# A change to a kernel

A Trainium2 kernel in raw Bass. Each change is traced through the code before it is run; then its result is given, and at the end why.

## The inputs

From the reference program:

~~~python
kernel_name = 'mk_decoder_preln_d1_seqx_r4_4fdc66'
~~~

The reference program's inputs, by name, type and shape:

~~~text
x: float32 [16, 256, 256]
ctx_1024: float32 [16, 77, 256]
L0_attn_W: float32 [256, 768]
L0_xattn_Wq: float32 [256, 256]
L0_xattn_bq: float32 [256]
L0_xattn_Wk: float32 [256, 256]
L0_xattn_bk: float32 [256]
L0_xattn_Wv: float32 [256, 256]
L0_xattn_bv: float32 [256]
L0_ffn_Wfc_s: float32 [256, 1024]
L0_ffn_bfc_s: float32 [1024]
L0_ffn_Wproj_s: float32 [1024, 256]
L0_ffn_bproj_s: float32 [256]
L0_ffn_Wr: float32 [256, 8]
L0_ffn_Wfc: float32 [8, 256, 1024]
L0_ffn_bfc: float32 [8, 1024]
L0_ffn_Wproj: float32 [8, 1024, 256]
L0_ffn_bproj: float32 [8, 256]
~~~

## The kernel

This version passes the check below. Parts that the changes do not touch are left out, as marked.

~~~python
from contextlib import ExitStack
import concourse.bass as bass
from concourse import mybir
F32 = mybir.dt.float32
F16 = mybir.dt.float16
I32 = mybir.dt.int32
U32 = mybir.dt.uint32
ALU = mybir.AluOpType
ACT = mybir.ActivationFunctionType
AX = mybir.AxisListType
ds = bass.ds
P = 128
LN_EPS = 1e-5
ATTN_EPS = 1e-6
W_SCALE = 256.0
# ... lines 16 to 21 stand in the diff
    B, S, D = x.shape
    CK = ctx_in.shape[1]
    E, _, H = fc.shape
    T = B * S
    TB = S // P
    TILES = T // P
    DK = D // P
    FC = H // P
# ... lines 30 to 33 left out
    ROW = D + E + 1
    HALVES = 2 * (E + 1)
    SCALE = float(D) ** -0.5 / (A_SCALE * A_SCALE)
# ... lines 37 to 48 left out
    with ExitStack() as stack:
        def sb(name, shape, dt):
            return stack.enter_context(nc.sbuf_tensor(name, shape, dt))
# ... lines 52 to 56 left out
        w2 = sb("w2_parts", [P, HALVES * 2048], F16)
        rows = sb("rows", [P, TILES, ROW], F32)
        rows16 = rows[:, :, :].bitcast(F16)
        rows_i = rows[:, :, :].bitcast(I32)
        stage1 = sb("stage_w1", [P, 1024], F32)
        stage2 = sb("stage_w2", [P, 4, 256], F32)
        ident = sb("ident", [P, P], F32)
        earlier = sb("earlier", [P, P], F16)
        ones16 = sb("ones16", [P, P], F16)
        NB1 = (E + 1) * FC
        bias_cols = sb("bias_columns", [P, NB1 + 2 * DK], F32)
        bq = bias_cols[:, NB1:NB1 + DK]
        bk = bias_cols[:, NB1 + DK:NB1 + 2 * DK]
        stats = sb("stats", [P, 3, TB, 6], F32)
        mv = sb("mean_var", [P, 3, TB, 2], F32)
        var_eps = sb("var_eps", [P, 3 * TB], F32)
# ... lines 73 to 89 stand in the diff
        FW = MW * TB + 512 + 1024 + 512 + 1024 + 1024 + 256
        fbuf = sb("expert_buffers", [P, FW], F32)
        at = [0]
        def cut(n):
            at[0] += n
            return fbuf[:, at[0] - n:at[0]]
        x2blk = cut(512).rearrange("p (t n) -> p t n", t=TB)
        xT = [cut(512).bitcast(F16).rearrange("p (l k n) -> p l k n", k=DK, l=2) for _ in range(2)]
        g32 = [cut(256) for _ in range(2)]
        gs = [cut(256).bitcast(F16).rearrange("p (l n) -> p l n", l=2) for _ in range(4)]
# ... lines 100 to 102 left out
        gate = [sb(f"gate{i}", [P, TB], F32) for i in range(2)]
        token = [sb(f"token{i}", [P, TB], I32) for i in range(SLOTS)]
        def words(w, first, halves):
            return w[:, first * 2048:(first + halves) * 2048].bitcast(F32)
        store = w2[:, 8 * 2048:16 * 2048].rearrange("p (b t l k n) -> p b t l k n", b=B, t=TB, l=2, k=DK)
        regions = [[words(w1, 12, 4), 0, 4096], [words(w1, 4, 4), 0, 4096], [words(w2, 4, 4), 0, 4096],
                   [words(w2, 0, 4), 0, 4096], [words(w1, 0, 4), 0, 4096]]
        def lend(n, pattern=None, **dims):
            for r in regions:
                if r[2] - r[1] >= n:
                    r[1] += n
                    ap = r[0][:, r[1] - n:r[1]]
# ... lines 115 to 122 stand in the diff
        halves16 = [h.bitcast(F16).rearrange("p (t l n) -> p t l n", t=TB, l=2) for h in halves32]
        xnT = [lend(DK * S).bitcast(F16).rearrange("p (t l k n) -> p t l k n", t=TB, l=2, k=DK) for _ in range(2)]
        expk = lend(TB * D, "p (t n) -> p t n", t=TB)
        expq = lend(DK * S, "p (k n) -> p k n", k=DK)
        kfeat = lend(TB * D, "p (t n) -> p t n", t=TB)
        qfeatT = lend(DK * S, "p (k n) -> p k n", k=DK)
# ... lines 129 to 135 stand in the diff
        fold_cols = lend(2 * DK + 1)
        v2 = lend(D)
        bv = lend(D)
        prob = lend(TB * CK, "p (t n) -> p t n", t=TB)
        probT = lend(S)
        wr = lend(DK * E, "p (k n) -> p k n", k=DK)
        wr16 = lend(DK * E).bitcast(F16).rearrange("p (k l n) -> p k l n", k=DK, l=2)
        pad_row = lend(ROW)
        bias_rows = lend(P)
        wq = xn[1]
        wkT, wqT = halves32[1].rearrange("p (k n) -> p k n", k=DK), xn[2]
        key_bias = fold_cols[:, 0:DK]
        row_cols = fold_cols[:, DK:2 * DK]
        row_bias = fold_cols[:, 2 * DK:2 * DK + 1]
# ... lines 150 to 152 left out
        def scratch(n):
            route[0][1] += n
            return scratch_words[:, route[0][1] - n:route[0][1]]
        TE = TILES * E
        def te(ap):
            return ap.rearrange("p (t e) -> p t e", e=E)
# ... lines 159 to 166 stand in the diff
        g1 = scratch(TILES)
        g2 = scratch(TILES)
        totals = scratch(TE).rearrange("p (e t) -> p e t", e=E)
        keep = scratch(TE).rearrange("p (e t) -> p e t", e=E)
        upto = scratch(TE).rearrange("p (e t) -> p e t", e=E)
        base = scratch(TE).rearrange("p (e t) -> p e t", e=E)
        place = te(scratch(TE))
        chosen = te(scratch(TE))
        dest_f = scratch(2 * TILES).rearrange("p (j t) -> p j t", j=2)
        nblk_i = scratch(E).bitcast(I32)
        nblk_i2 = scratch(E).bitcast(I32)
        nblk = scratch(E)
        ones_e = scratch(E)
        blk_end = scratch(E)
        first_row = scratch(E)
        past = scratch(NRT * E).rearrange("p (n e) -> p n e", e=E)
        iota_blk = scratch(NRT)
        iota_blk_i = scratch(NRT).bitcast(I32)
        blk_f = scratch(NRT)
        bank0 = pb("bank0", [P, 512])
        bank_kv = pb("bank_kv", [P, 2, 512])
        bank3 = pb("bank3", [P, 512])
        bank_st = pb("bank_st", [P, 2, 512])
# ... lines 190 to 203 stand in the diff
        biasT_ps = bank0[:, 0:NB1 + 2 * DK]
        count_ps = bank6[:, :].rearrange("p (j n) -> p j n", j=2)
        hid = [bank_st[:, c, :] for c in range(2)]
        ysum = [bank_kv[:, c, :].rearrange("p (t n) -> p t n", t=TB) for c in range(2)]
        s = {}
        for name in ("proj_loaded0 proj_loaded1 proj_hi proj_lo const_loaded x_loaded ctx_loaded w1_loaded w2_loaded "
# ... lines 210 to 221 stand in the diff
                     "y_stored0 y_stored1 y_added").split():
            s[name] = sem(name)
        block = stack.enter_context(nc.Block())
        def live(b):
            return not isinstance(b, int) or 0 <= b < B
        def got(eng, name, b):
            eng.wait_ge(s[name], b + 1)
        def got_if(eng, name, b):
            if isinstance(b, int):
                b = min(b, B - 1)
                if b < 0:
                    return
            eng.wait_ge(s[name], b + 1)
        def apart(eng):
            eng.wait_ge(s["ones_set"], 1)
# ... lines 237 to 261 left out
        def _(sp):
            def load(dst, src):
                sp.dma_start(dst, src).then_inc(s["const_loaded"], 16)
            sp.dma_start(rows[:, 0:TB, 0:D], tiles_of(x_rows, 0)).then_inc(s["x_loaded"], 16)
# ... lines 266 to 279 left out
            def load_half(half, before):
# ... lines 281 to 283 left out
                sp.wait_ge(s["w1_lo"], before)
                sp.dma_start(stage1[:, :], a).then_inc(s["w1_loaded"], 16)
                sp.wait_ge(s["w2_lo"], before)
# ... lines 287 to 292 left out
            def step(i):
# ... lines 294 to 310 left out
                if (isinstance(b, int) and 1 <= b < B) or not isinstance(b, int):
                    sp.wait_ge(s["x_loaded"], b * 16)
                    sp.dma_start(rows[:, ds(b * TB, TB), 0:D], tiles_of(x_rows, b)).then_inc(s["x_loaded"], 16)
# ... lines 314 to 319 left out
                if live(i - 1):
                    b = i - 1
                    sp.wait_ge(s["ctxT_done"], b)
                    sp.dma_start(ctx_sb[0:CK, :], ctx_in[ds(b, 1)].rearrange("b s d -> s (b d)"))\
                        .then_inc(s["ctx_loaded"], 16)
# ... lines 325 to 333 left out
            sp.wait_ge(s["logits_done"], B)
            sp.wait_ge(s["pads_stored"], PAD_STEPS * 16)
            def load_b2(G, e):
                sp.wait_ge(s["y_read"], G)
                src = bproj_s.rearrange("(a n) -> a n", a=1) if isinstance(e, int) else bproj[ds(e, 1)]
                sp.dma_start(b2blk, src.broadcast_to([P, D])).then_inc(s["b2_loaded"], 16)
# ... lines 340 to 342 left out
            def shared_block(G, parity):
                if isinstance(G, int) and G == 0:
                    sp.wait_ge(s["x2_stored"], B * 16)
# ... lines 346 to 355 left out
            sp.wait_ge(s["rows_sent"], 2 * TILES * 16)
# ... lines 357 to 359 left out
            def load_xT(n, parity):
                if not (isinstance(n, int) and n < 2):
                    sp.wait_ge(s["up_done"], FC * (n + (NSH - 1)))
                sp.dma_start_transpose(xT[parity].rearrange("p l k n -> p (l k) n"),
                                       rows16_dram[ds(n, 1)].rearrange("a r w -> (a r) w")).then_inc(s[f"xT_loaded{parity}"], 16)
# ... lines 365 to 381 left out
                        load_rows(2 * j + 4)
            load_xT(NRT - 1, (NRT - 1) % 2)
            load_b2(NRT - 2 + NSH, expert_of(NRT - 2))
# ... lines 385 to 390 stand in the diff
            pool.memset(earlier[:, :], 1.0).then_inc(s["pow_set"], 1)
            pool.wait_ge(s["pow_set"], 2)
            pool.affine_select(out=ident[:, :], in_=ident[:, :], compare_op=ALU.not_equal, fill=1.0,
                               base=0, pattern=[[-1, P]], channel_multiplier=1).then_inc(s["ident_set"], 1)
            pool.memset(pad_row.bitcast(I32)[:, ROW - 1:ROW], T).then_inc(s["pow_set"], 1)
            pool.wait_ge(s["pow_set"], 3)
            pool.affine_select(out=earlier[:, :], in_=earlier[:, :], compare_op=ALU.is_gt, fill=0.0,
                               base=0, pattern=[[1, P]], channel_multiplier=-1).then_inc(s["ident_set"], 1)
            def convert_lo(half, before):
                pool.wait_ge(s["w1_hi"], before + 1)
                pool.tensor_tensor(w1[:, ds(half * 2048 + 1024, 1024)], stage1[:, :], w1[:, ds(half * 2048, 1024)],
                                   ALU.subtract).then_inc(s["w1_lo"], 1)
            def step(i):
                if (half := half_of(i)) is not None:
                    convert_lo(half, half - 2 * E)
                if not isinstance(i, int) or i < B + LAG - 1:
                    pool.wait_ge(s["var_ready"], i + 3)
                    pool.tensor_tensor(rstd[:, :], var_eps[:, :], minus_half[:, :], ALU.pow)\
                        .then_inc(s["rstd_ready"], 1)
# ... lines 410 to 424 stand in the diff
                for j in range(2):
                    pool.indirect_dma_start(
                        out=rows_dram, out_offset=bass.IndirectOffsetOnAxis(ap=dest[:, j, t:t + 1].bitcast(U32), axis=0),
                        in_=rows[:, t, :], in_offset=None).then_inc(s["rows_sent"], 16)
            last_token = pool.to_reg(T - 1)
            def add_block(n, slot):
# ... lines 431 to 437 left out
                pool.tensor_tensor(carrier[:, :], minus_half[:, 0:1], minus_half[:, 0:1], ALU.add)\
                    .then_inc(s["carried"], 1)
                for t in range(TB):
                    pool.indirect_dma_start(
                        out=out_rows, out_offset=bass.IndirectOffsetOnAxis(ap=token[slot][:, t:t + 1].bitcast(U32), axis=0),
                        in_=ybuf[slot % 2][:, t, :], in_offset=None, bounds_check=last_token, oob_is_err=False,
                        compute_op=ALU.add).then_inc(s["y_added"], 16)
# ... lines 445 to 452 left out
        def _(act):
            def copy(dst, src, name):
                act.activation(dst, src, ACT.Copy).then_inc(s[name], 1)
            def convert_w1(half, before):
                act.wait_ge(s["w1_loaded"], (before + 1) * 16)
                act.activation(w1[:, ds(half * 2048, 1024)], stage1[:, :], ACT.Copy, scale=W_SCALE)
                act.activation(stage1[:, :], stage1[:, :], ACT.Copy, scale=W_SCALE).then_inc(s["w1_hi"], 1)
            def convert_w2(half, before):
                act.wait_ge(s["w2_loaded"], (before + 1) * 16)
                act.activation(w2[:, ds(half * 2048, 1024)], flat_stage[1], ACT.Copy, scale=W_SCALE)\
                    .then_inc(s["w2_hi"], 1)
            def high(n, b):
                got(act, f"xn{n + 1}_ready", b)
# ... lines 466 to 477 stand in the diff
                if live(i - 3):
                    b = i - 3
                    got(act, "smax_ready", b)
                    got_if(act, "pT_done", b - 1)
                    for t in range(TB):
                        op = act.activation(prob[:, t, :], sc_ps[:, t, :], ACT.Exp, bias=nbias[:, t:t + 1],
                                            scale=SCALE, accum_out=psum_p[:, t:t + 1])
                    op.then_inc(s["p_ready"], 1)
                if live(i - 4):
                    b = i - 4
                    got(act, "xn3_ready", b)
                    act.wait_ge(s["x2_stored"], (b + 1) * 16)
                    act.activation(rows16[:, ds(b * TB, TB), 0:D], xn[2], ACT.Copy, scale=A_SCALE)\
# ... lines 491 to 493 left out
                if live(i):
                    got(act, "kv_done", i)
                    got_if(act, "kfeat_ready", i - 1)
                    act.activation(expk, bank_kv[:, :, 0:D], ACT.Exp, scale=UNSCALE).then_inc(s["expk_ready"], 1)
                    got_if(act, "state_done", i - 1)
                    act.activation(kfeat, bank_kv[:, :, 0:D], ACT.Relu, scale=UNSCALE).then_inc(s["reluk_ready"], 1)
                    act.activation(vones[:, :, 0:D], bank_kv[:, :, D:2 * D], ACT.Copy, scale=UNSCALE)\
                        .then_inc(s["v_copied"], 1)
                if live(i - 3):
                    got(act, "pT_done", i - 3)
# ... lines 504 to 509 stand in the diff
                    got_if(act, "qfeat_ready", i - 1)
# ... lines 511 to 519 stand in the diff
                    act.wait_ge(s["wkT_done"], 1)
                    copy(wkT, wT_ps[0], "wkT_copied")
                    act.wait_ge(s["wqT_done"], 1)
                    copy(wqT, wT_ps[1], "wqT_copied")
# ... lines 524 to 533 stand in the diff
                        act.activation(key16[:, m, 0, :], k2T_ps[:, m, :], ACT.Identity, bias=key_bias[:, m:m + 1])
                    act.activation(row16[0:1, 0, :], row_ps[0:1, :], ACT.Identity, bias=row_bias[0:1, :])\
                        .then_inc(s["key_hi"], 1)
            high(0, 0)
            for k in range(DK):
                act.wait_ge(s[f"proj_loaded{k}"], 16)
                act.activation(proj16[:, k, 0, :], flat_stage[k][:, 0:3 * D], ACT.Copy, scale=W_SCALE)\
                    .then_inc(s["proj_hi"], 1)
            for i in range(-2, B + LAG + 1):
                step(i)
            act.wait_ge(s["route_step"], 1)
            act.activation(edlog, dlog, ACT.Exp).then_inc(s["exp_gate"], 1)
            def convert_last(half, w, stage, loaded, done):
                act.wait_ge(s[loaded], (HALVES - 2 * E + half + 1) * 16)
                act.activation(w[:, half * 2048:half * 2048 + 1024], stage, ACT.Copy, scale=W_SCALE).then_inc(s[done], 1)
            def body(G, parity, routed, before, at_start=False, slot=0, prior=None, nth=None):
                e = E
                if routed:
                    e = act.value_load(blk_expert[0:1, ds(G - NSH, 1)], min_val=0, max_val=E - 1)
                for f in range(FC):
                    got(act, "up_done", FC * G + f)
                    if not (isinstance(G, int) and FC * G + f < 2):
                        act.wait_ge(s["g_ready"], FC * G + (f - 1))
                    bias = bias_cols[:, ds(e * FC + f, 1)]
                    act.activation(g32[f % 2], hid[f % 2][:, 0:BLK], ACT.Gelu_apprx_tanh, bias=bias,
                                   scale=UNSCALE).then_inc(s["gelu_done"], 1)
                    if isinstance(G, int) and G < NSH:
                        if f == 2:
                            convert_last(G, w1, stage1[:, :], "w1_loaded", "w1_hi")
                        elif f == 4:
                            convert_last(G, w2, flat_stage[1], "w2_loaded", "w2_hi")
            act.wait_ge(s["logits_done"], B)
            stream(act, body)
# ... lines 567 to 572 stand in the diff
                    apart(dve)
                dve.wait_ge(s[name], count)
            def layer_norm(n, b):
                got_if(dve, f"hi{n + 1}_ready", b - 1)
                if n == 1 and isinstance(b, int) and b == 0:
                    dve.wait_ge(s["cols_done"], 1)
                for t in range(TB):
                    r = rows[:, ds(b * TB + t, 1), 0:D].rearrange("p a n -> p (a n)")
                    op = dve.tensor_scalar(xn[n][:, t, :], r, mv[:, n, t, 0:1],
                                           rstd[:, n * TB + t:n * TB + t + 1], ALU.subtract, ALU.mult)
                op.then_inc(s[f"xn{n + 1}_ready"], 1)
            def low(n, b):
                got(dve, f"hi{n + 1}_ready", b)
                dve.scalar_tensor_tensor(halves16[n][:, :, 1, :], xn[n], A_SCALE, halves16[n][:, :, 0, :],
                                         ALU.mult, ALU.subtract).then_inc(s[f"lo{n + 1}_ready"], 1)
            def split_w2(half, before):
# ... lines 589 to 601 stand in the diff
                    low(0, 0)
                    for k in range(DK):
                        dve.wait_ge(s["proj_hi"], k + 1)
                        op = dve.scalar_tensor_tensor(proj16[:, k, 1, :], flat_stage[k][:, 0:3 * D], W_SCALE,
                                                      proj16[:, k, 0, :], ALU.mult, ALU.subtract)
                    op.then_inc(s["proj_lo"], 1)
                if live(i - 3):
                    b = i - 3
                    got(dve, "scores_done", b)
                    got_if(dve, "p_ready", b - 1)
                    chain(dve.reduce_max(nmax[:, :], sc_ps, AX.X, negate=True), "smax_step", b + 1)
                    dve.tensor_scalar(nbias[:, :], nmax[:, :], SCALE, None, ALU.mult).then_inc(s["smax_ready"], 1)
                if live(i - 2):
                    low(1, i - 2)
                if live(i - 4):
                    b = i - 4
                    got(dve, "hi3_ready", b)
# ... lines 619 to 636 stand in the diff
                    got(dve, "reluk_ready", i)
                    dve.scalar_tensor_tensor(kfeat, expk, 1.0, kfeat, ALU.min, ALU.add).then_inc(s["kfeat_ready"], 1)
                if live(i + 1) and not (isinstance(i, int) and i == -1):
                    low(0, i + 1)
                if live(i - 3):
                    got(dve, "p_ready", i - 3)
                    dve.reciprocal(rinv[:, :], psum_p[:, :]).then_inc(s["rinv_ready"], 1)
                if live(i - 1):
                    b = i - 1
                    got(dve, "attn_done", b)
                    chain(dve.tensor_scalar(zden[:, :], bank_st[:, :, D], ATTN_EPS, None, ALU.add),
                          "z_step", 2 * b + 1)
                    chain(dve.reciprocal(zinv[:, :], zden[:, :]), "z_step", 2 * b + 2)
                    for t in range(TB):
                        r = rows[:, ds(b * TB + t, 1), 0:D].rearrange("p a n -> p (a n)")
                        op = dve.scalar_tensor_tensor(r, bank_st[:, t, 0:D], zinv[:, t:t + 1], r, ALU.mult, ALU.add)
                    op.then_inc(s["x1_ready"], 1)
                if live(i):
                    got(dve, "reluq_ready", i)
                    dve.scalar_tensor_tensor(qfeatT, expq, 1.0, qfeatT, ALU.min, ALU.add).then_inc(s["qfeat_ready"], 1)
# ... lines 657 to 665 left out
                if norms:
                    for n, b in norms:
# ... lines 668 to 670 left out
                        else:
                            got(dve, "x1_ready" if n == 1 else "x2_ready", b)
                        for t in range(TB):
                            r = rows[:, ds(b * TB + t, 1), 0:D].rearrange("p a n -> p (a n)")
                            op = dve.bn_stats(stats[:, n, t, :], r)
                    chain(op, "sums_step", i + 3, own=True)
                    for n, b in norms:
                        for t in range(TB):
                            op = dve.bn_aggr(mv[:, n, t, :], stats[:, n, t, :])
                    chain(op, "stats_step", i + 3)
                    dve.tensor_scalar(var_eps[:, :].rearrange("p (n t) -> p n t", n=3), mv[:, :, :, 1], LN_EPS, None,
                                      ALU.add).then_inc(s["var_ready"], 1)
                if live(i - 2):
                    b = i - 2
                    got(dve, "key_hi", b)
                    for m in range(DK):
                        dve.scalar_tensor_tensor(key16[:, m, 1, :], k2T_ps[:, m, :], key_bias[:, m:m + 1],
# ... lines 688 to 695 stand in the diff
            dve.memset(mv[:, :, :, :], 1.0)
            dve.memset(vones[:, :, D:D + 1], 1.0)
            dve.memset(sixteen, A_SCALE).then_inc(s["sixteen_set"], 1)
            dve.memset(ones16[:, :], 1.0).then_inc(s["ones_set"], 1)
            dve.wait_ge(s["ones_set"], 1)
            for i in range(-2, B + LAG + 1):
                step(i)
            def then(op):
                route_count[0] += 1
# ... lines 705 to 718 stand in the diff
                if part == 0:
                    dve.wait_ge(s["exp_gate"], 1)
                    then(dve.tensor_scalar(gden, edlog, 1.0, None, ALU.add))
                    then(dve.reciprocal(g1, gden))
                elif part == 1:
                    then(dve.tensor_tensor(g2, g1, edlog, ALU.mult))
                    dve.tensor_tensor(gated, hot[0], over_e(g1), ALU.mult)
                elif part == 2:
                    then(dve.tensor_tensor(chosen, hot[1], over_e(g2), ALU.mult))
                    then(dve.tensor_tensor(rows[:, :, D:D + E], gated, chosen, ALU.add))
                elif part == 3:
                    dve.wait_ge(s["counts_done"], 1)
                    then(dve.tensor_copy(totals, count_ps[:, 1, :].rearrange("p (t e) -> p e t", e=E)))
                elif part == 4:
                    then(dve.tensor_tensor_scan(upto.rearrange("p e t -> p (e t)"), keep.rearrange("p e t -> p (e t)"),
# ... lines 734 to 764 left out
            def evacuate(G, parity, shared, prior=None):
# ... lines 766 to 780 left out
                if shared:
                    dve.wait_ge(s["x2blk_loaded"], 16 * (G + 1))
                    dve.tensor_tensor(ybuf[parity], ybuf[parity], x2blk, ALU.add).then_inc(s["y_ready"], 1)
# ... lines 784 to 827 left out
        def _(pe):
            def tile(t):
                return slice(t * P, (t + 1) * P)
            PASSES = ((0, 0), (0, 1), (1, 0))
# ... lines 832 to 836 left out
            def fold_weights():
                pe.wait_ge(s["wkT_copied"], 1)
                pe.wait_ge(s["wqT_copied"], 1)
# ... lines 840 to 842 left out
                op.then_inc(s["fold_done"], 1)
# ... lines 844 to 852 left out
                op.then_inc(s["cols_done"], 1)
            def step(i):
# ... lines 855 to 864 left out
                if live(i - 3):
                    b = i - 3
                    pe.wait_ge(s["turned2"], 16 * (b + 1))
                    got(pe, "key_ready", b)
                    got(pe, "v2_ready", b)
                    if isinstance(b, int) and b == 0:
                        pe.wait_ge(s["sixteen_set"], 1)
                    for t in range(TB):
                        for l in range(2):
                            pe.matmul(sc_ps[:, t, :], sixteen[0:1, :], row16[0:1, l, :], start=l == 0, stop=False)
                        for k in range(DK):
                            for a, c in PASSES:
# ... lines 877 to 882 stand in the diff
                    pe.wait_ge(s["turned1"], 16 * (i + 1))
                    for t in range(TB):
                        for k in range(DK):
                            for a, c in PASSES:
                                op = pe.matmul(bank_kv[:, t, :], xnT[0][:, t, a, k, :], proj16[:, k, c, D:3 * D],
                                               start=(k, a, c) == (0, 0, 0), stop=(k, a, c) == (DK - 1, 1, 0))
                    op.then_inc(s["kv_done"], 1)
                    got_if(pe, "reluq_ready", i - 1)
                    for m in range(DK):
                        for k in range(DK):
                            for a, c in PASSES:
# ... lines 894 to 896 left out
                    op.then_inc(s["q_done"], 1)
                if isinstance(i, int) and i == 0:
                    pe.wait_ge(s["const_loaded"], 9 * 16)
                    n = NB1 + 2 * DK
                    pe.transpose(biasT_ps, bias_rows[0:n, :], ident[0:n, 0:n]).then_inc(s["biasT_done"], 1)
                    transpose_weight(wT_ps[0], wk).then_inc(s["wkT_done"], 1)
                    transpose_weight(wT_ps[1], wq).then_inc(s["wqT_done"], 1)
                if live(i - 3):
                    got(pe, "p_ready", i - 3)
                    for t in range(TB):
                        op = pe.transpose(pT_ps[0:CK, tile(t)], prob[:, t, :], ident[:, :])
                    op.then_inc(s["pT_done"], 1)
                if live(i - 1):
                    b = i - 1
                    got(pe, "state_copied", b)
                    got(pe, "qfeat_ready", b)
                    for t in range(TB):
                        for m in range(DK):
# ... lines 915 to 929 stand in the diff
                    if isinstance(b, int) and b == 0:
                        pe.wait_ge(s["bias_ready"], 1)
                    got_if(pe, "x2_ready", b - 1)
                    for t in range(TB):
                        op = pe.matmul(pv_ps[:, t, :], probT[0:CK, tile(t)], v2[0:CK, :], start=True, stop=True)
# ... lines 935 to 948 stand in the diff
                if live(i - 4):
                    b = i - 4
# ... lines 951 to 961 stand in the diff
                    op.then_inc(s["logits_done"], 1)
            pe.wait_ge(s["ident_set"], 1)
            for i in range(-2, B + LAG + 1):
                step(i)
            def up(G, parity, e, f):
# ... lines 967 to 969 left out
                for k in range(DK):
                    w_hi, w_lo = (w1[:, ds(e * 4096 + (k * 2048 + part * 1024 + f * P), P)] for part in range(2))
# ... lines 972 to 995 left out
            def body(G, parity, routed, before, at_start=False, slot=0, prior=None, nth=None):
                def expert_of(n):
                    return pe.value_load(blk_expert[0:1, ds(n, 1)], min_val=0, max_val=E - 1)
                if isinstance(G, int) and G == NSH:
                    pe.wait_ge(s["routed"], 1)
                    pe.wait_ge(s["w1_lo"], HALVES)
# ... lines 1002 to 1007 left out
                for f in range(FC):
                    if f == 0 and routed:
                        pe.wait_ge(s[f"xT_loaded{parity}"], 16 * nth)
                    if f == 2 and isinstance(G, int) and G == NSH:
                        pe.wait_ge(s["w2_lo"], HALVES)
                    up(G, parity, e, f)
                    if f >= 2:
                        down(G, parity, e, f - 2)
# ... lines 1016 to 1022 stand in the diff
                        pe.matmul(count_ps[:, 0, :], earlier[:, :], picked, start=True, stop=True)
                        pe.matmul(count_ps[:, 1, :], ones16[:, :], picked, start=True, stop=True)\
                            .then_inc(s["counts_done"], 1)
                if is_last(G):
                    for f in range(FC - 2, FC):
                        down(G, parity, e, f)
            pe.wait_ge(s["x1_ready"], B)
            pe.wait_ge(s["w1_lo"], 2)
            pe.wait_ge(s["w2_lo"], 2)
# ... lines 1032 to 1049 left out
~~~

## The check

Each version is built for the chip and then run in the instruction-level simulator with its race detector on. The run must end, and the outputs must be finite and agree with the reference within bounds. A version can fail by a data race, a semaphore race, a deadlock, NaN or inf, wrong values, a read of memory that it has not written, or a refusal by the build. The simulator fills memory that was never written with NaN and refuses most reads of bytes that still belong to an earlier tile.

## Change 1, to the kernel above

~~~diff
--- before.py
+++ after.py
@@ -16,6 +16,7 @@
 A_SCALE = 16.0
 UNSCALE = 1.0 / (W_SCALE * A_SCALE)
 LAG = 4
+TOP_STEPS = {19: range(0, 15), 20: range(15, 16)}
 SLOTS = 4
 def decoder_layer(nc, x, ctx_in, attn_w, wq_in, bq_in, wk_in, bk_in, wv_in, bv_in,
                   fc_s, bfc_s, proj_s, bproj_s, wr_in, fc, bfc, proj, bproj, out):
@@ -73,17 +74,14 @@
         minus_half = sb("minus_half", [P, 3 * TB], F32)
         carrier = sb("wait_carrier", [P, 1], F32)
         rstd = sb("rstd", [P, 3 * TB], F32)
+        shift = sb("shift", [P, TB], F32)
         nmax = sb("nmax", [P, TB], F32)
         nbias = sb("nbias", [P, TB], F32)
         psum_p = sb("p_sum", [P, TB], F32)
         rinv = sb("rinv", [P, TB], F32)
         zden = sb("z_den", [P, TB], F32)
         zinv = sb("z_inv", [P, TB], F32)
-        lg = sb("logits", [P, TB, E], F32)
-        max8 = sb("max8", [P, TB, 8], F32)
-        max8_at = sb("max8_at", [P, TB, 8], U32)
-        top = sb("top_values", [P, TILES, 2], F32)
-        top_f = sb("top_experts", [P, TILES, 2], F32)
+        top = sb("top_values", [P, 2, TILES], F32)
         dest = sb("dest_rows", [P, 2, TILES], I32)
         blk_expert = sb("block_expert", [P, NRT], I32)
         MW = ROW - D
@@ -115,8 +113,11 @@
                     return ap.rearrange(pattern, **dims) if pattern else ap
             raise ValueError("no room")
         proj16 = lend(DK * 3 * D).bitcast(F16).rearrange("p (k l n) -> p k l n", k=DK, l=2)
-        fold = lend(DK * D, "p (k n) -> p k n", k=DK)
-        wk = lend(DK * D, "p (k n) -> p k n", k=DK)
+        fold16 = lend(DK * D).bitcast(F16).rearrange("p (k l n) -> p k l n", k=DK, l=2)
+        wk32 = lend(DK * D)
+        wk = wk32.rearrange("p (k n) -> p k n", k=DK)
+        wv16 = wk32.bitcast(F16).rearrange("p (k l n) -> p k l n", k=DK, l=2)
+        row16_cols = lend(DK).bitcast(F16).rearrange("p (k l) -> p k l", k=DK)
         wv = lend(DK * D, "p (k n) -> p k n", k=DK)
         xn = [lend(TB * D, "p (t n) -> p t n", t=TB) for _ in range(3)]
         halves32 = [lend(TB * D) for _ in range(2)]
@@ -129,7 +130,7 @@
         vones = lend(TB * (D + 1), "p (t n) -> p t n", t=TB)
         state = lend(DK * (D + 1), "p (k n) -> p k n", k=DK)
         ctx_sb = lend(D)
-        ctxT = lend(DK * CK, "p (k n) -> p k n", k=DK)
+        ctxT16 = lend(DK * CK).bitcast(F16).rearrange("p (k l n) -> p k l n", k=DK, l=2)
         key16 = lend(DK * CK).bitcast(F16).rearrange("p (k l n) -> p k l n", k=DK, l=2)
         row16 = lend(CK).bitcast(F16).rearrange("p (l n) -> p l n", l=2)
         sixteen = lend(P // 2).bitcast(F16)
@@ -159,8 +160,10 @@
         hot = [te(scratch(TE)) for _ in range(2)]
         gated = te(scratch(TE))
         picked = scratch(TE).bitcast(F16)[:, 0:TE]
-        iota_te = te(scratch(TE))
-        iota_i = scratch(TE).bitcast(I32)
+        logits = te(scratch(TE))
+        place_at = scratch(TILES)
+        below_i = scratch(E).bitcast(I32)
+        below_e = scratch(E)
         dlog = scratch(TILES)
         edlog = scratch(TILES)
         gden = scratch(TILES)
@@ -190,14 +193,14 @@
         bank6 = pb("bank6", [P, 512])
         bank7 = pb("bank7", [P, 512])
         qps = bank3[:, :].rearrange("p (k n) -> p k n", k=DK)
-        ctxT_ps = bank7[:, 0:DK * CK].rearrange("p (k n) -> p k n", k=DK)
+        ctxT_ps = bank6[:, 256:256 + DK * CK].rearrange("p (k n) -> p k n", k=DK)
         k2T_ps = bank7[:, 256:256 + DK * CK].rearrange("p (k n) -> p k n", k=DK)
         row_ps = bank7[:, 256 + DK * CK:256 + DK * CK + CK]
         v2_ps = bank7[:, 0:D]
         sc_ps = bank7[:, 0:TB * CK].rearrange("p (t n) -> p t n", t=TB)
         pT_ps = bank7[:, 0:S]
         pv_ps = bank0[:, :].rearrange("p (t n) -> p t n", t=TB)
-        lg_ps = bank6[:, 0:TB * E].rearrange("p (t n) -> p t n", t=TB)
+        lg_ps = bank6[:, 0:TILES * E].rearrange("p (t n) -> p t n", t=TILES)
         wT_ps = [bank7[:, :].rearrange("p (k n) -> p k n", k=DK), bank6[:, :].rearrange("p (k n) -> p k n", k=DK)]
         fold_ps = bank7[:, :].rearrange("p (k n) -> p k n", k=DK)
         cols_ps = bank6[:, 0:2 * DK + 1]
@@ -210,12 +213,12 @@
                      "x2_stored pads_stored ones_set ident_set pow_set biasT_done bias_ready sixteen_set wr_hi wr_ready "
                      "sums_step stats_step var_ready rstd_ready xn1_ready xn2_ready xn3_ready "
                      "hi1_ready hi2_ready hi3_ready lo1_ready lo2_ready lo3_ready turned1 turned2 turned3 "
-                     "kv_done q_done expk_ready v_copied expq_ready reluk_ready reluq_ready kfeat_ready qfeat_ready "
+                     "shift_ready kv_done q_done expk_ready v_copied expq_ready reluk_ready reluq_ready kfeat_ready qfeat_ready "
                      "state_done state_copied attn_done z_step x1_ready "
-                     "wkT_done wqT_done wkT_copied wqT_copied fold_done cols_done fold_ready "
-                     "ctxT_done ctxT_copied k2v2_done key_hi key_ready v2_ready "
+                     "wkT_done wqT_done wkT_copied wqT_copied fold_done cols_done fold_hi wv_hi cols_hi fold_ready "
+                     "ctxT_done ctxT_hi ctxT_lo k2v2_done key_hi key_ready v2_ready "
                      "scores_done smax_step smax_ready p_ready rinv_ready pT_done pT_copied pv_done x2_ready "
-                     "logits_done logits_copied max_step top_step top_ready w1_hi w2_hi w1_lo w2_lo "
+                     "logits_done top_step below_set w1_hi w2_hi w1_lo w2_lo "
                      "route_step route_iota exp_gate counts_done picked_ready routed rows_sent "
                      "up_done gelu_done g_hi g_ready down_done y_read y_ready "
                      "meta_taken carried meta_loaded xT_loaded0 xT_loaded1 x2blk_loaded b2_loaded "
@@ -385,6 +388,7 @@
             load_b2(NRT - 1 + NSH, expert_of(NRT - 1))
         @block.gpsimd
         def _(pool):
+            pool.iota(below_i, [[1, E]], base=-E, channel_multiplier=0).then_inc(s["below_set"], 1)
             pool.memset(minus_half[:, :], -0.5)
             pool.memset(pad_row, 0.0).then_inc(s["pow_set"], 1)
             pool.memset(ident[:, :], 0.0).then_inc(s["pow_set"], 1)
@@ -410,15 +414,14 @@
             steps(pool, step, LAG, B)
             pool.wait_ge(s["logits_done"], B)
             pool.wait_ge(s["lo3_ready"], B)
-            pool.iota(iota_i, [[0, TILES], [1, E]], base=0, channel_multiplier=0).then_inc(s["route_iota"], 1)
             pool.iota(iota_blk_i, [[1, NRT]], base=0, channel_multiplier=0).then_inc(s["route_iota"], 1)
             pool.memset(keep, 1.0).then_inc(s["route_iota"], 1)
             pool.memset(ones_e, 1.0)
-            pool.wait_ge(s["route_iota"], 3)
+            pool.wait_ge(s["route_iota"], 2)
             pool.memset(keep[:, :, 0:1], 0.0).then_inc(s["route_iota"], 1)
             pool.iota(rows_i[:, :, ROW - 1], [[P, TILES]], base=0, channel_multiplier=1)\
                 .then_inc(s["route_iota"], 1)
-            pool.wait_ge(s["route_iota"], 5)
+            pool.wait_ge(s["route_iota"], 4)
             pool.wait_ge(s["routed"], 1)
             pool.wait_ge(s["pads_stored"], PAD_STEPS * 16)
             for t in range(TILES):
@@ -466,12 +469,22 @@
                 if not (isinstance(b, int) and b == 0):
                     act.wait_ge(s[f"turned{n + 1}"], 16 * b)
                 act.activation(halves16[n][:, :, 0, :], xn[n], ACT.Copy, scale=A_SCALE).then_inc(s[f"hi{n + 1}_ready"], 1)
+            def norm_first(b):
+                act.wait_ge(s["shift_ready"], b)
+                got(act, "lo1_ready", b - 1)
+                for t in range(TB):
+                    op = act.activation(xn[0][:, t, :], rows[:, b * TB + t, 0:D], ACT.Identity,
+                                        bias=shift[:, t:t + 1], scale=rstd[:, t:t + 1])
+                op.then_inc(s["xn1_ready"], 1)
             def step(i):
                 if live(i - 1):
                     got(act, "state_done", i - 1)
                     copy(state, bank_st[:, :, 0:D + 1], "state_copied")
                 if live(i - 2):
                     high(1, i - 2)
+                if live(i - 2):
+                    got(act, "ctxT_done", i - 2)
+                    copy(ctxT16[:, :, 0, :], ctxT_ps, "ctxT_hi")
                 half = half_of(i)
                 if half is not None:
                     convert_w1(half, half - 2 * E)
@@ -504,6 +517,7 @@
                     got_if(act, "pv_done", i - 4)
                     copy(probT[0:CK, :], pT_ps[0:CK, :], "pT_copied")
                 if live(i + 1) and not (isinstance(i, int) and i == -1):
+                    norm_first(i + 1)
                     high(0, i + 1)
                 if live(i):
                     got(act, "q_done", i)
@@ -511,9 +525,6 @@
                     act.activation(expq, qps, ACT.Exp, scale=UNSCALE).then_inc(s["expq_ready"], 1)
                     got_if(act, "attn_done", i - 1)
                     act.activation(qfeatT, qps, ACT.Relu, scale=UNSCALE).then_inc(s["reluq_ready"], 1)
-                if live(i - 2):
-                    got(act, "ctxT_done", i - 2)
-                    copy(ctxT, ctxT_ps, "ctxT_copied")
                 if isinstance(i, int) and i == 0:
                     act.wait_ge(s["biasT_done"], 1)
                     copy(bias_cols[:, :], biasT_ps, "bias_ready")
@@ -524,10 +535,13 @@
                     act.activation(wr16[:, :, 0, :], wr, ACT.Copy, scale=W_SCALE).then_inc(s["wr_hi"], 1)
                 if isinstance(i, int) and i == 1:
                     act.wait_ge(s["fold_done"], 1)
-                    act.activation(fold, fold_ps, ACT.Copy, scale=A_SCALE)
+                    act.activation(fold16[:, :, 0, :], fold_ps, ACT.Copy, scale=A_SCALE).then_inc(s["fold_hi"], 1)
+                    act.wait_ge(s["wkT_done"], 1)
+                    act.activation(wv16[:, :, 0, :], wv, ACT.Copy, scale=W_SCALE).then_inc(s["wv_hi"], 1)
                     act.wait_ge(s["cols_done"], 1)
-                    act.activation(fold_cols, cols_ps, ACT.Copy, scale=A_SCALE).then_inc(s["fold_ready"], 1)
-                    act.wait_ge(s["fold_ready"], 1)
+                    act.activation(row16_cols[:, :, 0], cols_ps[:, DK:2 * DK], ACT.Copy, scale=A_SCALE)
+                    act.activation(fold_cols, cols_ps, ACT.Copy, scale=A_SCALE).then_inc(s["cols_hi"], 1)
+                    act.wait_ge(s["cols_hi"], 1)
                 if live(i - 2):
                     got(act, "k2v2_done", i - 2)
                     for m in range(DK):
@@ -567,6 +581,7 @@
         @block.vector
         def _(dve):
             route_count = [0]
+            top_count = [0]
             def chain(op, name, count, own=False):
                 op.then_inc(s[name], 1)
                 if own:
@@ -589,13 +604,40 @@
                 dve.wait_ge(s["w2_hi"], before + 1)
                 dve.scalar_tensor_tensor(w2[:, ds(half * 2048 + 1024, 1024)], flat_stage[1], W_SCALE,
                                          w2[:, ds(half * 2048, 1024)], ALU.mult, ALU.subtract).then_inc(s["w2_lo"], 1)
+            def top_two(batches):
+                ts = slice(batches[0] * TB, (batches[-1] + 1) * TB)
+                n = (batches[-1] + 1 - batches[0]) * TB
+                values, best, second, part = logits[:, ts, :], hot[0][:, ts, :], hot[1][:, ts, :], chosen[:, ts, :]
+                at, at_e = place_at[:, ts], place_at[:, ts].rearrange("p (t a) -> p t a", a=1).broadcast_to([P, n, E])
+                below = below_e[:, :].rearrange("p (a e) -> p a e", a=1).broadcast_to([P, n, E])
+                def of(j):
+                    return top[:, j, ts].rearrange("p (t a) -> p t a", a=1).broadcast_to([P, n, E])
+                got(dve, "logits_done", batches[-1])
+                if batches[0] == 0:
+                    dve.wait_ge(s["below_set"], 1)
+                    count_top(dve.tensor_copy(below_e, below_i))
+                count_top(dve.tensor_scalar(values, lg_ps[:, ts, :], UNSCALE, None, ALU.mult))
+                count_top(dve.tensor_reduce(top[:, 0, ts], values, AX.X, ALU.max))
+                for j, out_hot in enumerate((best, second)):
+                    count_top(dve.tensor_tensor(part, values, of(j), ALU.is_equal))
+                    count_top(dve.tensor_tensor(part, part, below, ALU.mult))
+                    count_top(dve.tensor_reduce(at, part, AX.X, ALU.min))
+                    count_top(dve.tensor_tensor(out_hot, below, at_e, ALU.is_equal))
+                    if j == 0:
+                        count_top(dve.scalar_tensor_tensor(values, best, -3.0e38, values, ALU.mult, ALU.add))
+                        count_top(dve.tensor_reduce(top[:, 1, ts], values, AX.X, ALU.max))
+            def count_top(op):
+                top_count[0] += 1
+                chain(op, "top_step", top_count[0])
             def step(i):
-                if live(i - 5):
-                    got(dve, "logits_done", i - 5)
-                    dve.tensor_scalar(lg[:, :, :], lg_ps, UNSCALE, None, ALU.mult).then_inc(s["logits_copied"], 1)
                 if live(i + 1) or live(i - 2) or live(i - 4):
                     dve.wait_ge(s["rstd_ready"], i + 2)
-                for n, b in ((1, i - 2), (2, i - 4), (0, i + 1)):
+                if i == -1:
+                    layer_norm(0, 0)
+                elif live(i + 1):
+                    dve.scalar_tensor_tensor(shift[:, :], mv[:, 0, :, 0], -1.0, rstd[:, 0:TB], ALU.mult, ALU.mult)\
+                        .then_inc(s["shift_ready"], 1)
+                for n, b in ((1, i - 2), (2, i - 4)):
                     if live(b):
                         layer_norm(n, b)
                 if isinstance(i, int) and i == -1:
@@ -619,18 +661,12 @@
                     dve.scalar_tensor_tensor(rows16[:, ds(b * TB, TB), D:2 * D], xn[2], A_SCALE,
                                              rows16[:, ds(b * TB, TB), 0:D], ALU.mult, ALU.subtract)\
                         .then_inc(s["lo3_ready"], 1)
-                if live(i - 5):
-                    b = i - 5
-                    apart(dve)
-                    got(dve, "logits_copied", b)
-                    for t in range(TB):
-                        op = dve.max(max8[:, t, :], lg[:, t, :])
-                    chain(op, "max_step", b + 1, own=True)
-                    for t in range(TB):
-                        op = dve.max_index(max8_at[:, t, :], max8[:, t, :], lg[:, t, :])
-                    chain(op, "top_step", b + 1)
-                    dve.tensor_copy(top[:, ds(b * TB, TB), :], max8[:, :, 0:2])
-                    dve.tensor_copy(top_f[:, ds(b * TB, TB), :], max8_at[:, :, 0:2]).then_inc(s["top_ready"], 1)
+                if i in TOP_STEPS:
+                    top_two(TOP_STEPS[i])
+                if live(i - 2):
+                    got(dve, "ctxT_hi", i - 2)
+                    dve.tensor_tensor(ctxT16[:, :, 1, :], ctxT_ps, ctxT16[:, :, 0, :], ALU.subtract)\
+                        .then_inc(s["ctxT_lo"], 1)
                 if (half := half_of(i)) is not None:
                     split_w2(half, half - 2 * E)
                 if live(i):
@@ -688,8 +724,17 @@
                                                  key16[:, m, 0, :], ALU.add, ALU.subtract)
                     dve.scalar_tensor_tensor(row16[0:1, 1, :], row_ps[0:1, :], row_bias[0:1, :], row16[0:1, 0, :],
                                              ALU.add, ALU.subtract).then_inc(s["key_ready"], 1)
-                    dve.tensor_tensor(v2[0:CK, :], v2_ps[0:CK, :], bv[0:CK, :], ALU.add).then_inc(s["v2_ready"], 1)
+                    dve.scalar_tensor_tensor(v2[0:CK, :], v2_ps[0:CK, :], 1.0 / W_SCALE, bv[0:CK, :],
+                                             ALU.mult, ALU.add).then_inc(s["v2_ready"], 1)
                 if isinstance(i, int) and i == 1:
+                    dve.wait_ge(s["fold_hi"], 1)
+                    dve.scalar_tensor_tensor(fold16[:, :, 1, :], fold_ps, A_SCALE, fold16[:, :, 0, :],
+                                             ALU.mult, ALU.subtract)
+                    dve.wait_ge(s["wv_hi"], 1)
+                    dve.scalar_tensor_tensor(wv16[:, :, 1, :], wv, W_SCALE, wv16[:, :, 0, :], ALU.mult, ALU.subtract)
+                    dve.wait_ge(s["cols_hi"], 1)
+                    dve.scalar_tensor_tensor(row16_cols[:, :, 1], cols_ps[:, DK:2 * DK], A_SCALE, row16_cols[:, :, 0],
+                                             ALU.mult, ALU.subtract).then_inc(s["fold_ready"], 1)
                     dve.wait_ge(s["wr_hi"], 1)
                     dve.scalar_tensor_tensor(wr16[:, :, 1, :], wr, W_SCALE, wr16[:, :, 0, :], ALU.mult, ALU.subtract)\
                         .then_inc(s["wr_ready"], 1)
@@ -705,14 +750,9 @@
                 chain(op, "route_step", route_count[0])
             def over_e(ap):
                 return ap.rearrange("p (t a) -> p t a", a=1).broadcast_to([P, TILES, E])
-            dve.wait_ge(s["top_ready"], B)
-            then(dve.tensor_tensor(dlog, top[:, :, 1], top[:, :, 0], ALU.subtract))
-            dve.wait_ge(s["route_iota"], 4)
-            dve.tensor_copy(iota_te.rearrange("p t e -> p (t e)"), iota_i)
+            then(dve.tensor_tensor(dlog, top[:, 1, :], top[:, 0, :], ALU.subtract))
+            dve.wait_ge(s["route_iota"], 3)
             then(dve.tensor_copy(iota_blk, iota_blk_i))
-            for j in range(2):
-                op = dve.tensor_tensor(hot[j], iota_te, top_f[:, :, j:j + 1].broadcast_to([P, TILES, E]), ALU.is_equal)
-            then(op)
             dve.tensor_tensor(picked.rearrange("p (t e) -> p t e", e=E), hot[0], hot[1], ALU.add)\
                 .then_inc(s["picked_ready"], 1)
             def route(part):
@@ -877,6 +917,14 @@
                                 op = pe.matmul(sc_ps[:, t, :], xnT[1][:, t, a, k, :], key16[:, k, c, :],
                                                start=False, stop=(k, a, c) == (DK - 1, 1, 0))
                     op.then_inc(s["scores_done"], 1)
+                if live(i - 2):
+                    b = i - 2
+                    pe.wait_ge(s["ctx_loaded"], (b + 1) * 16)
+                    if b == 0:
+                        pe.wait_ge(s["fold_ready"], 1)
+                    for k in range(DK):
+                        op = pe.transpose(ctxT_ps[:, k, :], ctx_sb[0:CK, tile(k)], ident[0:CK, 0:CK])
+                    op.then_inc(s["ctxT_done"], 1)
                 if live(i):
                     if isinstance(i, int) and i == 0:
                         pe.wait_ge(s["proj_lo"], 1)
@@ -915,15 +963,6 @@
                             op = pe.matmul(bank_st[:, t, 0:D + 1], qfeatT[:, m, tile(t)], state[:, m, :],
                                            start=m == 0, stop=m == DK - 1)
                     op.then_inc(s["attn_done"], 1)
-                if live(i - 2):
-                    b = i - 2
-                    pe.wait_ge(s["ctx_loaded"], (b + 1) * 16)
-                    got_if(pe, "pT_copied", b - 1)
-                    if isinstance(b, int) and b == 0:
-                        pe.wait_ge(s["fold_ready"], 1)
-                    for k in range(DK):
-                        op = pe.transpose(ctxT_ps[:, k, :], ctx_sb[0:CK, tile(k)], ident[0:CK, 0:CK])
-                    op.then_inc(s["ctxT_done"], 1)
                 if live(i - 3):
                     b = i - 3
                     got(pe, "pT_copied", b)
@@ -935,14 +974,20 @@
                     op.then_inc(s["pv_done"], 1)
                 if live(i - 2):
                     b = i - 2
-                    got(pe, "ctxT_copied", b)
+                    got(pe, "ctxT_lo", b)
                     for m in range(DK):
                         for k in range(DK):
-                            pe.matmul(k2T_ps[:, m, :], fold[:, k, tile(m)], ctxT[:, k, :], start=k == 0, stop=k == DK - 1)
+                            for a, c in PASSES:
+                                pe.matmul(k2T_ps[:, m, :], fold16[:, k, a, tile(m)], ctxT16[:, k, c, :],
+                                          start=(k, a, c) == (0, 0, 0), stop=(k, a, c) == (DK - 1, 1, 0))
                     for k in range(DK):
-                        pe.matmul(row_ps[0:1, :], row_cols[:, k:k + 1], ctxT[:, k, :], start=k == 0, stop=k == DK - 1)
+                        for a, c in PASSES:
+                            pe.matmul(row_ps[0:1, :], row16_cols[:, k, a:a + 1], ctxT16[:, k, c, :],
+                                      start=(k, a, c) == (0, 0, 0), stop=(k, a, c) == (DK - 1, 1, 0))
                     for k in range(DK):
-                        op = pe.matmul(v2_ps[0:CK, :], ctxT[:, k, :], wv[:, k, :], start=k == 0, stop=k == DK - 1)
+                        for a, c in PASSES:
+                            op = pe.matmul(v2_ps[0:CK, :], ctxT16[:, k, a, :], wv16[:, k, c, :],
+                                           start=(k, a, c) == (0, 0, 0), stop=(k, a, c) == (DK - 1, 1, 0))
                     op.then_inc(s["k2v2_done"], 1)
                 if isinstance(i, int) and i == 1:
                     fold_weights()
@@ -951,11 +996,10 @@
                     pe.wait_ge(s["turned3"], 16 * TB * (b + 1))
                     if isinstance(b, int) and b == 0:
                         pe.wait_ge(s["wr_ready"], 1)
-                    got_if(pe, "logits_copied", b - 1)
                     for t in range(TB):
                         for k in range(DK):
                             for a, c in PASSES:
-                                op = pe.matmul(lg_ps[:, t, :],
+                                op = pe.matmul(lg_ps[:, b * TB + t, :],
                                                store[:, ds(b, 1), t, a, k, :].rearrange("p b n -> p (b n)"),
                                                wr16[:, k, c, :], start=(k, a, c) == (0, 0, 0),
                                                stop=(k, a, c) == (DK - 1, 1, 0))
@@ -1016,7 +1060,6 @@
                     elif before is not None:
                         down(G - 1, 1 - parity, e_before, FC - 2 + f)
                     if f == 1 and isinstance(G, int) and G == 0:
-                        pe.wait_ge(s["logits_copied"], B)
                         pe.wait_ge(s["ident_set"], 2)
                         pe.wait_ge(s["ones_set"], 1)
                         pe.wait_ge(s["picked_ready"], 1)
~~~

### Trace

1. The hunks in order.
   - TOP_STEPS: step 19 takes batches 0..14, step 20 takes 15.
   - SBUF: `shift` added; `lg`, `max8`, `max8_at`, `top_f` gone; `top` is [P, 2, TILES].
   - Lent memory: `fold16`; `wk32` shared by `wk` and `wv16`; `row16_cols`; `ctxT16`.
   - Scratch: `logits`, `place_at`, `below_i`, `below_e` replace the two iota buffers.
   - PSUM: `ctxT_ps` moves from bank7 to bank6 at 256; `lg_ps` covers all tiles of bank6.
   - Semaphores: shift_ready, fold_hi, wv_hi, cols_hi, ctxT_hi, ctxT_lo and below_set are new; ctxT_copied, logits_copied, max_step and top_ready are gone.
   - Pool: early iota; route_iota counts drop by one.
   - ACT: `norm_first`, earlier ctxT copy, high halves of fold, wv and columns.
   - DVE: `top_two`, shift, ctxT low half, v2 rescale, low halves.
   - PE: ctxT transposes earlier, fp16 passes, logits at `b * TB + t`, two waits gone.

2. Shapes. `x2blk` is 512 words, so TB=2 with D=256; DK=2, S=256. The scheduled batches 0..15 give B=16, TILES=32. E=8 gives HALVES=18 and TE=256. Then `lg_ps` takes columns 0:256 of bank6 and `ctxT_ps` starts at 256. With CK=77 it ends at 410. Each lies in one bank. The last step is B+LAG=20, so both entries of TOP_STEPS run.

3. Lent space. Region 0: proj16 1536, fold16 512, wk32 512, row16_cols 2, wv 512, xn[0] 512 make 3586 of 4096. Does the extra 2 matter? xn[1] would end at 4098, so it moves to region 1. Region 1 then holds xn[1], xn[2], two halves32, two xnT, expk and expq: 8×512=4096, exactly full. xnT starts at word 2048, so its byte offset within the region is a multiple of the 32 the transpose asks for. Kfeat, qfeatT, vones, state and the rest come to about 3601 in region 2; small pieces go back to region 0. The printed buffers fit. The scratch allocation lines are left out; its names are cut one after another and do not alias, and its total shrinks.

4. First norm. DVE at i=-1 runs `layer_norm(0, 0)`, xn1_ready=1. At i=0 DVE makes shift_ready=1 and ACT `norm_first(1)` waits shift_ready 1 and lo1_ready 1, then makes xn1_ready=2; `high(0, 1)` waits 2. At i=14, b=15: waits 15 and 15, result 16. Two engines increment xn1_ready, but ACT's first one follows shift_ready, which DVE emits after its own. The formula is x*rstd - mean*rstd, the same value.
   Can shift or rstd be rewritten under ACT? DVE `low(0, i+1)` waits hi1_ready(i+1), which follows norm_first on ACT, and it precedes the var_ready that releases Pool and precedes the next shift. The same wait orders ACT's read of `rows` before the x1 update. xn[0] is refilled only after `got(act, "lo1_ready", b - 1)`. Closed.

5. Weight folding at i=1. ACT writes fold16 high, fold_hi; DVE reads fold_ps after it, so the two readers of bank7 are ordered. `wv16` overwrites `wk`: ACT waits wkT_done, when the transpose of wk has completed. The body of `fold_weights` is left out; its waits name the transposed copies wkT and wqT. ACT reads cols_ps twice, then cols_hi; DVE waits it before its read of bank6. `fold_ready` comes from the last DVE write. PE step 2 waits fold_ready before its first ctxT transpose into bank6, so cols_ps has been read by then. The fold_cols readers on ACT have the cols_hi wait.

6. Context path, b=i-2. PE transposes, ctxT_done=b+1; ACT copies, ctxT_hi; DVE subtracts, ctxT_lo; PE waits ctxT_lo before k2T. The next transpose follows on PE, after both reads. ACT's next write of ctxT16 waits ctxT_done(b+1), which completes behind k2v2(b) in PE order, as the Trainium skill (TensorE) says that matmuls complete in program order. Bank6 in one step: transposes, both reads, then logits(i-4) after the ctxT_lo wait. For i>17 no ctxT is live. The removed pT_copied wait guarded bank7 columns that ctxT no longer uses; k2v2 in bank7 still follows pv's `got(pe, "pT_copied", b)`.
   Deadlock? At step 2 PE needs fold_ready from step 1 of ACT and DVE, and these need nothing from PE after its step 1. In a middle step, DVE reaches ctxT_hi after scores(i-3), which PE issues before the transposes. No cycle.

7. Arithmetic. Fold is scaled by 16, ctx by 1, as before; wv by 256, undone by `1.0 / W_SCALE` in v2. The passes start at (0,0,0) and stop at (1,1,0). Dropping low×low costs about 2^-22 relative. Groups in a bank are sequential, so a start clearing bits in bank6 or bank7 cuts no open group.

8. `top_two`. below is -8..-1; equal lanes keep below, others 0; the minimum is the lowest index. best is one-hot; -3e38 sinks the winner while 0 times it leaves the rest. The second pass is the same. Each op is chained on top_step, which only DVE raises. below_i is written by Pool, covered by `dve.wait_ge(s["below_set"], 1)` before the copy. dlog reads `top` after the last chain wait.

9. Removed waits. logits(b) now go to their own columns, so no overwrite needs logits_copied. count_ps overwrites lg_ps: PE waits picked_ready, after all top_two reads. route_iota: blk 1, keep 2, keep column 3, rows 4; DVE waits 3 and Pool 4, consistent, all from Pool in order.

10. Bank6 at step 19. DVE raises lo3_ready for batch 15, then waits logits_done 15 and reads `lg_ps[:, 0:30, :]`. PE may write logits(15), columns 240:256, once turned3 reaches 16*TB*16. Can the two meet? No semaphore leads from the DVE read to that matmul. The bytes are disjoint, but the Trainium skill (PSUM) says a write and a read in one bank and quadrant collide at disjoint columns too. The matmul, though, needs DMA transposes of the low half raised just before, and the Trainium skill (DMA) puts a DMA near 2 µs, mostly completion. DVE has a tiny copy and a 240-column read to do, well under 1 µs, if logits(14) is done. PE issued logits(14) in step 18, before the last norm and its DMA store. In time they stay apart; by semaphores alone they do not. At step 20 the wait is logits_done 16 and no PE write to bank6 is left before picked_ready.

11. Weighing. Synchronisation of bytes, counts, room and values all close. The one open exposure is step 10: a bank meeting with disjoint bytes, kept apart by DMA latency only; a check that asks for ordering per bank would report it as a race. The riskiest new access is the DVE read of `lg_ps` at step 19, closed for its own bytes by `got(dve, "logits_done", batches[-1])`. A pass is the likelier result, with the bank conflict as the alternative.

Verdict before the run: it passes the check (chance of passing: 66 in 100).

### Result

The version failed with a data race.

~~~text
PsumBankConflict: PSUM bank conflict (core 0): PE WRITE(bank6) and the earlier DVE READ(bank6) both use PSUM bank 6, partitions 0-31, and nothing orders them: the earlier instruction is DVE instruction #612 and engine PE is only synchronized with DVE instructions through #610.
Prior Instruction I-6334 : DVE TensorScalarPtr wait:S[top_step]>=1 out=[dt.float32@w1_parts_set+9216:[[18432, 128], [1, 240]]] in=[dt.float32@bank6_set:[[512, 128], [1, 240]], 0.000244140625] op0=AluOpType.mult reverse0=False op1=AluOpType.bypass reverse1=False apply_transpose=False is_tensor_scalar_addr=False is_scalar_tensor_tensor=False is_tensor_tensor_scan=False negate_second_output=False  update:S[top_step]++1
Current Instruction I-11650 :  PE Matmult wait:S[turned3]>=512 out=[dt.float32@bank6_set+240:[[512, 128], [1, 8]]] in=[dt.float16@w2_parts_set+14576:[[36864, 128], [1, 8]], dt.float16@w2_parts_set+31744:[[36864, 128], [1, 128]]] start_tensor_calc=True stop_tensor_calc=False tile_size=(128, 128) tile_position=(0, 0) 
~~~

## Trying a fix

Step 10 found this fault. DVE #612 is the `top_two([0..14])` scaling read, columns 0:240; the PE write at +240 is logits(15), whose `turned3` wait of 512 carries order only through DVE #610. PE must wait for that read: `top_step` 2, after the `below_e` copy's 1.

~~~diff
--- before.py
+++ after.py
@@ -997,4 +997,6 @@
                     if isinstance(b, int) and b == 0:
                         pe.wait_ge(s["wr_ready"], 1)
+                    if b == B - 1:
+                        pe.wait_ge(s["top_step"], 2)
                     for t in range(TB):
                         for k in range(DK):
~~~

The scaling read raises `top_step` to 2, so logits(15) now follows it. DVE reaches that read needing only `logits_done` 15, raised by PE in step 18, and `below_set`, so no cycle forms. Later `top_step` increments are chained behind the counted ones. The step 20 read waits for `logits_done` 16, and the counts wait for `picked_ready`. What remains open is the routing after step 19 and the final values, which the failing run never reached. Chance of passing: 86 in 100.

The patched version passed the check.

The run confirms that the wait on `top_step` 2 orders logits(15) behind the 240-column read, and the check finds no second fault behind the first; the patched version was not run on a chip. The patch cures the fault, giving up the overlap of those accesses. The forecast's "needing only" is too narrow: step 19 on DVE also waits for `rstd_ready` and `hi3_ready`, neither of which needs logits(15).

## Why change 1 failed

The rule is the Trainium skill's, in its PSUM page: accesses of two engines are kept apart by bank and quadrant, whichever columns they use. Before the change `got_if(pe, "logits_copied", b - 1)` made PE wait for the previous DVE read of bank6. A chip raises `PSUM_COLLISION` if the two overlap in time, with wrong data possible; whether they do depends on timing.

The trace in hindsight. Step 10 wrote "by semaphores alone they do not", then set it aside because "In time they stay apart". The forecast gave most weight to DMA latency, although step 11 kept the bank conflict as the alternative. The stated check has a race detector, so step 10's own finding should have decided the forecast.

The timing argument was also weak. It says that PE issued logits(14) "before the last norm". In PE's step 18 the pv matmuls of batch 15 come before logits(14). The last norm waits for `x2_ready`, which likely follows pv in lines left out, so it may start before logits(14) finishes. The patched version no longer rests on that timing.

Step 9 closed the removed `logits_copied` wait with "their own columns", which covers bytes but not the bank. Step 11 repeated this by closing the read "for its own bytes". Step 1 also miscounted with "two waits gone": PE lost three without a replacement, `got_if(pe, "pT_copied", b - 1)`, `got_if(pe, "logits_copied", b - 1)` and `pe.wait_ge(s["logits_copied"], B)`.

To carry over. When a PSUM buffer's slots become separate columns of one bank and the per-slot wait is removed, look for a path of semaphores and program order between any two accesses by different engines to that bank in the same 32-partition quadrant, in either direction and reads and writes alike, whichever columns they use. A gap covered only by DMA latency is an unordered pair.
